# A change to a kernel

A Trainium2 kernel in Tile. Each change is traced through the code before it is run; then its result is given, and at the end why.

## The kernel

This version passes the check below.

~~~python
from collections import deque
from contextlib import ExitStack
import concourse.bass as bass
import concourse.tile as tile
from concourse import mybir
from concourse.bass import ts
from concourse._compat import with_exitstack
F32 = mybir.dt.float32
F32R = mybir.dt.float32r
U8 = mybir.dt.uint8
AF = mybir.ActivationFunctionType
ALU = mybir.AluOpType
PSUM = bass.MemoryType.PSUM
@with_exitstack
def lstm_ffn(ctx: ExitStack, tc: tile.TileContext, x, cond, wx_d, wh_d, b_d, k0_d, k1_d, k2_d, s0_d, s1_d, s2_d, out):
    nc = tc.nc
    P = 128
    N, T, D = x.shape
    H = cond.shape[1]
    G = 4 * H
    NQ = 4
    HQ = H // NQ
    F0 = k0_d.shape[1]
    F1 = k1_d.shape[1]
    FC0, FC1 = F0 // P, F1 // P
    SB = 16
    NB = T // SB
    TB = SB * N
    SH = 4
    GATES = (3, 0, 1, 2)
    AHEAD = 10
    X_STEPS = 21
    FIRST_CHORE = 3
    W2_STEP = 24
    WARM_UP = 8
    const = ctx.enter_context(tc.tile_pool(name="const", bufs=1))
    xpool = ctx.enter_context(tc.tile_pool(name="x", bufs=4))
    gpool = ctx.enter_context(tc.tile_pool(name="xg", bufs=26))
    apool = ctx.enter_context(tc.tile_pool(name="act", bufs=24))
    hpool = ctx.enter_context(tc.tile_pool(name="hist", bufs=2))
    cell = ctx.enter_context(tc.tile_pool(name="cell", bufs=2))
    upool = ctx.enter_context(tc.tile_pool(name="bits", bufs=4))
    ps_g = ctx.enter_context(tc.tile_pool(name="ps_g", bufs=1, space=PSUM))
    ps_f = ctx.enter_context(tc.tile_pool(name="ps_f", bufs=4, space=PSUM))
    ps_o = ctx.enter_context(tc.tile_pool(name="ps_o", bufs=2, space=PSUM))
    ctx.enter_context(tc.manual_schedule())
    def act(shape, dtype, name):
        return apool.tile(shape, dtype, tag="act", name=name)
    xq = {}
    def load_x(i, half, engines, part=slice(0, SB // 2)):
        if part.start == 0:
            xq[i, half] = xpool.tile([P, SB // 2, HQ], F32, tag="x", name=f"x{i}_{half}")
        t0 = i * SB + half * (SB // 2)
        for q in range(NQ):
            engines[q % len(engines)].dma_start(
                out=xq[i, half][q * N : (q + 1) * N, part],
                in_=x[:, t0 + part.start : t0 + part.stop, ts(q, HQ)],
            )
    bias_tile = const.tile([P, 352], F32, name="bias")
    bias = bias_tile[:, : 5 * HQ].rearrange("p (g j) -> p g j", g=5)
    wh = const.tile([P, 2, G], F32, name="wh")
    wx = const.tile([P, 2, G], F32, name="wx")
    w0 = const.tile([P, 2, F0], F32R, name="w0")
    w1 = const.tile([P, FC0, F1], F32R, name="w1")
    w2 = const.tile([P, 2, FC1, P], F32R, name="w2")
    warm = const.tile([P, 40], F32, name="warm")
    nc.vector.memset(warm, 0.0)
    idle = const.tile([P, 512], mybir.dt.bfloat16, name="idle")
    nc.vector.memset(idle, 0.0)
    def rows(t, q):
        return t[q * 32 : (q + 1) * 32]
    def load_gates(t, w_d, slots, engines, chunks=slice(0, 2)):
        w_rows = w_d.rearrange("(p b) g -> p b g", b=2)
        s0, n, g0 = slots[0], len(slots), GATES[slots[0]]
        for engine, half in zip(engines, (slice(0, P // 2), slice(P // 2, P))):
            engine.dma_start(
                out=t[half, chunks, s0 * H : (s0 + n) * H], in_=w_rows[half, chunks, g0 * H : (g0 + n) * H]
            )
    load_x(0, 0, [nc.sync, nc.scalar], slice(0, SB // 4))
    for k in range(2):
        load_gates(wx, wx_d, (2, 3), [nc.sync, nc.scalar], slice(k, k + 1))
    load_x(0, 0, [nc.sync, nc.scalar], slice(SB // 4, SB // 2))
    b_rows = b_d.rearrange("(g q j) -> q g j", g=4, q=NQ)
    for q in range(NQ):
        nc.gpsimd.dma_start(out=rows(bias, q)[:, 1:], in_=b_rows[q].partition_broadcast(N))
    nc.gpsimd.tensor_copy(bias[:, 0], bias[:, 4])
    for slot in range(2):
        load_gates(wx, wx_d, (slot,), [nc.sync, nc.scalar])
    load_x(0, 1, [nc.sync, nc.scalar])
    load_gates(wh, wh_d, (0,), [nc.sync, nc.scalar])
    load_gates(wh, wh_d, (1, 2, 3), [nc.sync, nc.scalar])
    nc.scalar.activation(warm[:, 1:2], warm[:, :1], AF.Sigmoid)
    h_first = const.tile([P, HQ], F32, name="h_first")
    nc.gpsimd.dma_start(out=h_first, in_=cond.rearrange("n (q j) -> q n j", q=NQ))
    scales = []
    for i, s_d in enumerate((s0_d, s1_d, s2_d)):
        s = const.tile([P, 1], F32, name=f"s{i}")
        nc.gpsimd.dma_start(out=s, in_=s_d.partition_broadcast(P))
        scales.append(s)
    load_x(1, 0, [nc.sync])
    load_x(1, 1, [nc.sync])
    k0_rows = k0_d.rearrange("(s p b) g -> s p b g", s=2, b=2)
    k0_bits = []
    for i in range(2):
        t = act([P, 2, F0], U8, f"k0_{i}")
        nc.sync.dma_start(out=t, in_=k0_rows[i])
        k0_bits.append(t)
    sgn2, nsgn2, nsgn = [], [], []
    for i, s in enumerate(scales[:2]):
        g2 = const.tile([P, 1], F32, name=f"sgn2_{i}")
        nc.gpsimd.tensor_scalar(g2, s, 0.0, 4.0, ALU.is_ge, ALU.mult)
        nc.gpsimd.tensor_scalar(g2, g2, -2.0, 0.0, ALU.add, ALU.add)
        gn2 = const.tile([P, 1], F32, name=f"nsgn2_{i}")
        nc.gpsimd.tensor_scalar(gn2, g2, -1.0, 0.0, ALU.mult, ALU.add)
        gn = const.tile([P, 1], F32, name=f"nsgn_{i}")
        nc.gpsimd.tensor_scalar(gn, g2, -0.5, 0.0, ALU.mult, ALU.add)
        sgn2.append(g2)
        nsgn2.append(gn2)
        nsgn.append(gn)
    total = const.tile([P, 1], F32, name="total")
    nc.gpsimd.tensor_tensor(total, scales[0], sgn2[0], ALU.mult)
    nc.gpsimd.tensor_tensor(total, total, scales[1], ALU.mult)
    nc.gpsimd.tensor_tensor(total, total, sgn2[1], ALU.mult)
    nc.gpsimd.tensor_tensor(total, total, scales[2], ALU.mult)
    minus1 = const.tile([P, 1], F32, name="minus1")
    nc.gpsimd.memset(minus1, -1.0)
    k1_rows = k1_d.rearrange("(k p) f -> k p f", p=P)
    k2_rows = k2_d.rearrange("(k p) f -> p k f", p=P)
    bits = {}
    def load_bits(i):
        if i >= FC0 + 2:
            return
        t = bits[i] = upool.tile([P, 1024], U8, tag="bits", name=f"bits{i}")
        if i < FC0:
            nc.sync.dma_start(out=t, in_=k1_rows[i])
        else:
            nc.sync.dma_start(out=t.rearrange("p (k f) -> p k f", k=4), in_=k2_rows[:, ts(i - FC0, 4), :])
    def make_w0(k, half):
        cols = ts(half, F0 // 2)
        tmp = act([P, F0 // 2], F32, f"w0t{k}{half}")
        nc.scalar.activation(tmp, k0_bits[0][:, k, cols], AF.Identity, scale=sgn2[0])
        return lambda: nc.vector.scalar_tensor_tensor(
            w0[:, k, cols], k0_bits[1][:, k, cols], nsgn2[0], tmp, ALU.mult, ALU.add
        )
    def make_w1(k):
        nc.scalar.activation(w1[:, k, :], bits[k], AF.Identity, bias=nsgn[1], scale=sgn2[1])
        load_bits(4 + k)
    def make_w2(k, m):
        nc.scalar.activation(
            w2[:, m, ts(k, 4)].rearrange("p k (q j) -> p k q j", q=NQ),
            bits[FC0 + k].rearrange("p (k q m j) -> p m k q j", k=4, q=NQ, m=2)[:, m],
            AF.Identity,
            bias=minus1,
            scale=2.0,
        )
    xT = {}
    def turn_x(i, half, part=slice(0, SB // 2)):
        if part.start == 0:
            xT[i, half] = act([P, SB // 2, 2, N], F32, f"xT{i}_{half}")
        nc.vector.transpose(
            xT[i, half][:, part], xq[i, half][:, part].rearrange("p t (j b) -> p t b j", b=2)
        )
    wx_q = wx.rearrange("p k (g q j) -> p k q g j", g=4, q=NQ)
    wh_q = wh.rearrange("p k (g q j) -> p k q g j", g=4, q=NQ)
    xg = {}
    load = [0]
    def x_part(p, t, k, slots, start):
        i, s = divmod(t, SB // 2)
        for q in range(NQ):
            nc.tensor.matmul(
                p[q * N : (q + 1) * N, t % 2, slots],
                xT[i // 2, i % 2][:, s, k, :],
                wx_q[:, k, q, slots],
                start=start,
                stop=False,
                skip_group_check=True,
            )
    def x_bank(t):
        return ps_f.tile([P, 2, 4, HQ], F32, tag="pf", name=f"px{t}")
    def evict_x(p, t):
        xg[t] = gpool.tile([P, 2, 4 * HQ], F32, tag="xg", name=f"xg{t}")
        b = bias[:, :4].rearrange("p g j -> p (g j)").unsqueeze(1).to_broadcast([P, 2, 4 * HQ])
        load[0] += 1
        nc.vector.tensor_tensor(xg[t], p.rearrange("p t g j -> p t (g j)"), b, ALU.add)
    def next_x(half):
        if half < 2 * NB:
            load[0] += 1
            turn_x(*divmod(half, 2))
            if half + 4 < 2 * NB:
                load_x(*divmod(half + 4, 2), [nc.sync])
    def x_products(t0, t1):
        for t in range(t0, t1, 2):
            p = x_bank(t)
            for s in range(2):
                for k in range(2):
                    x_part(p, t + s, k, slice(0, 4), s == 0 and k == 0)
                    if s == 1 and k == 1:
                        evict_x(p, t)
                        half, left = divmod(t + 2, SB // 2)
                        if left == SB // 4:
                            next_x(half + 1)
                    yield 2
    hist, hparts = {}, {}
    gates = [ps_g.tile([P, n, HQ], F32, tag=f"gates{n}", name=f"gates{n}") for n in (3, 1)]
    def gates_from_h(t, hT):
        for g, slots in zip(gates, (slice(0, 3), slice(3, 4))):
            for k in range(2):
                for q in range(NQ):
                    nc.tensor.matmul(
                        g[q * N : (q + 1) * N],
                        hT[:, k, :],
                        wh_q[:, k, q, slots],
                        start=False,
                        stop=(k == 1),
                        skip_group_check=True,
                    )
    def gates_from_x(t):
        x_t = xg[t // 2 * 2][:, t % 2].rearrange("p (g j) -> p g j", g=4)
        nc.scalar.copy(gates[0], x_t[:, :3])
        nc.scalar.copy(gates[1], x_t[:, 3:])
    def cell_step(t, c):
        sig = cell.tile([P, 3, HQ], F32, tag="sig", name=f"sig{t}")
        cand = cell.tile([P, HQ], F32, tag="cand", name=f"cand{t}")
        nc.scalar.activation(sig[:, 0:2, :], gates[0][:, 1:3], AF.Sigmoid)
        nc.scalar.activation(cand, gates[0][:, 0], AF.Tanh)
        nc.scalar.activation(sig[:, 2, :], gates[1][:, 0], AF.Sigmoid)
        kept = cell.tile([P, HQ], F32, tag="kept", name=f"kept{t}")
        nc.vector.tensor_mul(kept, sig[:, 1, :], c)
        new = cell.tile([P, HQ], F32, tag="new", name=f"new{t}")
        nc.vector.tensor_mul(new, sig[:, 0, :], cand)
        c = cell.tile([P, HQ], F32, tag="c", name=f"c{t}")
        nc.vector.tensor_add(c, kept, new)
        th = cell.tile([P, HQ], F32, tag="th", name=f"th{t}")
        nc.scalar.activation(th, c, AF.Tanh)
        h = cell.tile([P, HQ], F32, tag="h", name=f"h{t}")
        nc.vector.tensor_mul(
            h.rearrange("p (b j) -> p j b", b=2),
            sig[:, 2, :].rearrange("p (j b) -> p j b", b=2),
            th.rearrange("p (j b) -> p j b", b=2),
        )
        i, s = divmod(t, SH)
        if s == 0:
            hist[i] = hpool.tile([P, 2, SH * N], F32, tag="hist", name=f"hist{i}")
        hT = hist[i][:, :, ts(s, N)]
        nc.vector.transpose(hT, h.rearrange("p (b j) -> p b j", b=2))
        if t + 1 < T:
            gates_from_x(t + 1)
        return c, hT
    def split_h(i):
        b, s = divmod(i, SB // SH)
        if s == 0:
            hparts[b] = (
                hpool.tile([P, 2, TB], F32R, tag="hhi", name=f"hhi{b}"),
                hpool.tile([P, 2, TB], F32R, tag="hlo", name=f"hlo{b}"),
            )
        hi, lo = (p[:, :, ts(s, SH * N)] for p in hparts[b])
        full = hist.pop(i)
        nc.scalar.copy(hi, full)
        nc.vector.tensor_tensor(lo, full, hi, ALU.subtract)
    def evict(p, name):
        hi, lo = act([P, TB], F32R, f"{name}h"), act([P, TB], F32R, f"{name}l")
        nc.scalar.activation(hi, p, AF.Relu)
        nc.vector.scalar_tensor_tensor(lo, p, 0.0, hi, ALU.max, ALU.subtract)
        return hi, lo
    def output(b, po):
        for half in range(2):
            o = act([P, SB // 2, 2, 32], F32, f"o{b}_{half}")
            for m in range(2):
                nc.vector.transpose(
                    o[:, :, m, :], po[m][:, ts(half, TB // 2)].rearrange("p (t n) -> p t n", n=N)
                )
                yield
            o = o.rearrange("p t m j -> p t (m j)")
            nc.vector.scalar_tensor_tensor(o, o, total, xq[b, half], ALU.mult, ALU.add)
            store(b, half, o, [nc.sync])
            yield
    def store(b, half, o, engines):
        t0 = b * SB + half * (SB // 2)
        for q in range(NQ):
            engines[q % len(engines)].dma_start(
                out=out[:, t0 : t0 + SB // 2, ts(q, HQ)], in_=o[q * N : (q + 1) * N]
            )
    def last_output(b, po, m, os):
        for half in range(2):
            if m == 0:
                os.append(act([P, SB // 2, 2, 32], F32, f"o{b}_{half}"))
            nc.vector.transpose(
                os[half][:, :, m, :], po[m][:, ts(half, TB // 2)].rearrange("p (t n) -> p t n", n=N)
            )
            o, res = os[half][:, :, m, :], xq[b, half][:, :, ts(m, 32)]
            if m == 0:
                nc.scalar.activation(o, o, AF.Identity, scale=total)
                nc.gpsimd.tensor_tensor(o, o, res, ALU.add)
            else:
                nc.vector.scalar_tensor_tensor(o, o, total, res, ALU.mult, ALU.add)
                store(b, half, os[half].rearrange("p t m j -> p t (m j)"), [nc.sync, nc.scalar])
    def ffn_block(b):
        hi, lo = hparts.pop(b)
        a0 = []
        for m in range(FC0):
            p = ps_f.tile([P, TB], F32, tag="pf", name=f"p0_{b}_{m}")
            for n, (k, a) in enumerate(((0, hi), (0, lo), (1, hi), (1, lo))):
                nc.tensor.matmul(p, w0[:, k, ts(m, P)], a[:, k, :], start=(n == 0), stop=(n == 3))
                if n < 3:
                    yield 1
            a0.append(evict(p, f"a0_{b}_{m}"))
            yield 1
        for half in range(2):
            load_x(b, half, [nc.sync])
        po = [ps_o.tile([P, TB], F32, tag="po", name=f"po{b}_{m}") for m in range(2)]
        a1, os = {}, []
        def layer2(pairs):
            for m, k in pairs:
                for n in range(2):
                    nc.tensor.matmul(
                        po[m], w2[:, m, k], a1[k][n], start=(k == 0 and n == 0), stop=(k == FC1 - 1 and n == 1)
                    )
                    yield 1
                if k == FC1 - 1 and b == NB - 1:
                    last_output(b, po, m, os)
        p1 = {}
        order = [(m, k) for ks in (range(0, 6), range(6, FC0)) for m in (0, 1) for k in ks]
        order += [(m, k) for m in range(2, FC1) for k in range(FC0)]
        for m, k in order:
            if k == 0:
                p1[m] = ps_f.tile([P, TB], F32, tag="pf", name=f"p1_{b}_{m}")
            for n in range(2):
                nc.tensor.matmul(
                    p1[m],
                    w1[:, k, ts(m, P)],
                    a0[k][n],
                    start=(k == 0 and n == 0),
                    stop=(k == FC0 - 1 and n == 1),
                )
                if not (k == FC0 - 1 and n == 1):
                    yield 1
            if k == FC0 - 1:
                a1[m] = evict(p1.pop(m), f"a1_{b}_{m}")
                yield 1
                if m >= 2 and m < FC1 - 1:
                    yield from layer2([(0, m - 2), (1, m - 2)])
        last = FC1 - 1
        yield from layer2([(0, last - 2), (0, last - 1), (1, last - 2)])
        yield from layer2([(0, last), (1, last - 1), (1, last)])
        if b < NB - 1:
            outputs.append(output(b, po))
    outputs = deque()
    p_idle = ps_f.tile([P, TB], F32, tag="pf", name="p_idle")
    for g in gates:
        g = g.rearrange("p g j -> p (g j)")
        nc.tensor.matmul(g, idle[:, :P], idle[:, : g.shape[1]], start=True, stop=True)
    for n in range(WARM_UP):
        nc.tensor.matmul(p_idle, idle[:, :P], idle, start=True, stop=True)
    turn_x(0, 0, slice(0, SB // 4))
    turn_x(0, 0, slice(SB // 4, SB // 2))
    for i in range(4):
        load_bits(i)
    for half in range(2):
        load_x(2, half, [nc.sync])
    hT = const.tile([P, 2, N], F32, name="hT_first")
    c = cell.tile([P, HQ], F32, tag="c", name="c_first")
    nc.vector.memset(c, 0.0)
    banks = [x_bank(t) for t in range(0, SB // 2, 2)]
    late, early = slice(0, 2), slice(2, 4)
    for k, t in [(k, t) for t0 in (0, SB // 4) for k in range(2) for t in range(t0, t0 + SB // 4)]:
        x_part(banks[t // 2], t, k, early, t % 2 == 0 and k == 0)
    for t in range(SB // 2):
        for k in range(2):
            x_part(banks[t // 2], t, k, late, False)
        if t % 2:
            evict_x(banks[t // 2], t - 1)
        if t == 1:
            turn_x(0, 1)
    nc.vector.transpose(hT, h_first.rearrange("p (j b) -> p b j", b=2))
    for _ in x_products(SB // 2, AHEAD):
        pass
    gates_from_x(0)
    def ffn():
        for b in range(NB):
            yield from ffn_block(b)
    chores = deque()
    chores += [lambda k=k, h=h: make_w0(k, h) for k in range(2) for h in range(2)]
    chores += [lambda k=k: make_w1(k) for k in range(FC0)]
    chores2 = deque(lambda k=k, m=m: make_w2(k, m) for k in range(2) for m in range(2))
    splits, w0_parts = deque(), deque()
    work = x_products(AHEAD, T)
    total_x = (T - AHEAD) * 4
    total_ffn = (NB - 1) * (4 * FC0 + 2 * FC0 * FC1 + 4 * FC1)
    done = 0
    for t in range(T):
        load[0] = 0
        gates_from_h(t, hT)
        c, hT = cell_step(t, c)
        if t % SH == SH - 1:
            splits.append(t // SH)
        if outputs and next(outputs[0], "end") == "end":
            outputs.popleft()
        if t == X_STEPS:
            work, done = ffn(), 0
        goal = (t + 1) * total_x // X_STEPS if t < X_STEPS else (t + 1 - X_STEPS) * total_ffn // (T - X_STEPS)
        while done < goal:
            done += next(work)
        if t == X_STEPS - 1:
            next(work, None)
        if splits and (load[0] < 2 or t >= X_STEPS or t == SH * splits[0] + 2 * SH - 1):
            split_h(splits.popleft())
        else:
            if t >= FIRST_CHORE and chores:
                part = chores.popleft()()
                if part is not None:
                    w0_parts.append(part)
            elif t >= W2_STEP and chores2:
                chores2.popleft()()
            if w0_parts and load[0] < 2:
                w0_parts.popleft()()
    for n, _ in enumerate(work):
        if outputs and n % 4 == 0 and next(outputs[0], "end") == "end":
            outputs.popleft()
_INS = [
    "x", "cond_1024", "L0_cond_Wx", "L0_cond_Wh", "L0_cond_b",
    "L0_ffn_k0", "L0_ffn_k1", "L0_ffn_k2", "L0_ffn_s0", "L0_ffn_s1", "L0_ffn_s2",
]
def kernel(**inputs):
    import numpy as _np
    import concourse.bacc as _bacc
    import concourse.tile as _tile
    from concourse import mybir as _mybir
    from concourse.bass_utils import run_bass_kernel_spmd as _run
    nc = _bacc.Bacc("TRN2", target_bir_lowering=False, num_devices=1)
    arrays, args = {}, []
    for name in _INS:
        a = _np.ascontiguousarray(inputs[name])
        arrays[f"in_{name}_dram"] = a
        args.append(nc.dram_tensor(f"in_{name}_dram", a.shape, _mybir.dt.from_np(a.dtype), kind="ExternalInput").ap())
    x = inputs["x"]
    args.append(nc.dram_tensor("out_dram", x.shape, _mybir.dt.float32, kind="ExternalOutput").ap())
    with _tile.TileContext(nc) as tc:
        lstm_ffn(tc, *args)
    r = _run(nc, [arrays], core_ids=[0])
    return r.results[0]["out_dram"]
~~~

## The check

Each version is built for the chip and then run in the instruction-level simulator with its race detector on. The run must end, and the outputs must be finite and agree with the reference within bounds. A version can fail by a data race, a semaphore race, a deadlock, NaN or inf, wrong values, a read of memory that it has not written, or a refusal by the build. The simulator fills memory that was never written with NaN and refuses most reads of bytes that still belong to an earlier tile. Tile gives a tile its slot at its first write; tiles of one tag take their slots in the order in which the code first writes them, while other ready work may be reordered; a deadlock over slots is found when the kernel is built.

## Change 1, to the kernel above

~~~diff
--- before.py
+++ after.py
@@ -164,6 +164,7 @@
     wh_q = wh.rearrange("p k (g q j) -> p k q g j", g=4, q=NQ)
     xg = {}
     load = [0]
+    turns = deque()
     def x_part(p, t, k, slots, start):
         i, s = divmod(t, SB // 2)
         for q in range(NQ):
@@ -197,8 +198,10 @@
                     if s == 1 and k == 1:
                         evict_x(p, t)
                         half, left = divmod(t + 2, SB // 2)
-                        if left == SB // 4:
-                            next_x(half + 1)
+                        if left == 2 and half + 1 < 2 * NB:
+                            turns.append(half + 1)
+                        if left == 6 and turns:
+                            next_x(turns.popleft())
                     yield 2
     hist, hparts = {}, {}
     gates = [ps_g.tile([P, n, HQ], F32, tag=f"gates{n}", name=f"gates{n}") for n in (3, 1)]
@@ -402,6 +405,8 @@
             done += next(work)
         if t == X_STEPS - 1:
             next(work, None)
+        if turns and load[0] < 2:
+            next_x(turns.popleft())
         if splits and (load[0] < 2 or t >= X_STEPS or t == SH * splits[0] + 2 * SH - 1):
             split_h(splits.popleft())
         else:
~~~

### Trace

1. Hunks.
 - Hunk 1 adds a Python `deque` named `turns`, with no memory behind it.
 - Hunk 2: in `x_products`, half+1 is queued at `left == 2` and `next_x` runs at `left == 6`, instead of at `left == 4`. This touches `xT` (tag act), `xq` (tag x) and `load[0]`.
 - Hunk 3: after each step's products, `next_x(turns.popleft())` runs if `load[0] < 2`. It stands before the tests of `load[0]` that gate `split_h` and `w0_parts`.

2. Sizes. N=32 (four quarters fill 128 partitions), so TB=512. T is not printed. With 26 xg slots, about ten tiles freed by step 21 and T a multiple of 16, T=64 fits and a larger T does not. Take T=64, NB=4, FC0=FC1=8.

3. Is `xT` written before `x_part` reads it? Half h+1 is first read at t=8h+8. It is queued at t=8h and popped at the latest by `if left == 6 and turns`, at t=8h+4. Half 2 is queued at t=8, in the prelude `x_products(SB // 2, AHEAD)`, and popped by the loop. Half 8 is barred by `half + 1 < 2 * NB`. Every turn precedes its reads, in FIFO order.

4. Slots. `next_x` still turns `xq` half h before it loads half h+4 into tag x (4 slots), so that order holds. Act tiles before the FFN: 2 k0, 8 xT, 4 w0t = 14 of 24, so a swap between xT and w0t blocks nothing there.

5. What does the moved `load[0] += 1` do to its consumers? The goal is `(t + 1) * 216 // 21`. An eviction falls at each 8 units, number e at x-time 8+2e. Evictions finished after t=0..20: 1,2,3,5,6,7,9,10,11,12,14,15,16,18,19,20,21,23,24,25,27.

6. Turns under the new rule. Queued: half 2 before the loop, then halves 3..7 at e=4,8,12,16,20. The inner pop is tried at e=2,6,10,14,18,22,26.
 - t0: one eviction, then the loop pops half 2, load 2.
 - t3: e4,e5, load 2. t4: e6 pops half 3, load 2.
 - t6: e8,e9, load 2. t7: e10 pops half 4, load 2.
 - t9, t12, t15: one eviction each, then the loop pops 5, 6, 7, load 2.
 - t10, t13, t17, t20: two evictions, load 2.
 Load is below 2 at the gates only at t=1,2,5,8,11,14,16,18,19.

7. `split_h`: splits are appended at t=3,7,11,15,19 and run at t=5,8,11,16,19. Each is no later than its forced step 4i+7, so `hparts[0]` is complete and the two hist slots are safe.

8. `w0_parts`: a pop needs the else branch (no split this step) and `load[0] < 2`. Chores add parts at t=3,4,6,7, in order (0,0),(0,1),(1,0),(1,1). The low-load steps from t=5:
 - t5 split 0; t8 split 1; t11 split 2.
 - t14: splits empty, pop (0,0).
 - t16: split 3.
 - t18: pop (0,1).
 - t19: split 4.
 - t20: load 2, no pop.
 Two parts, (1,0) and (1,1), remain after t=20.

9. Check of the count against the old code: its loads below 2 fall at t=1,2,4,5,7,8,9,11,12,14,15,18,19, with splits at 4,7,11. Pops then come at t=5,8,9,12, and all four are done long before 21. The method agrees with the passing version.

10. At t=21 `work, done = ffn(), 0`, and the goal is 576//43 = 13. The loop `while done < goal` emits 13 matmuls before the gate at the foot of the step. `for n, (k, a) in enumerate(((0, hi), (0, lo), (1, hi), (1, lo)))` makes the third one read `w0[:, 1, ts(0, P)]`. The only writer of those bytes is part (1,0), the `scalar_tensor_tensor` into `w0[:, k, cols]`; its chore at t=6 wrote only `tmp`. That part is popped at the end of t=21, after the read in program order.

11. Could scheduling mend this? Dependencies follow traced order, so the later write of `w0[:, 1]` is a write after read and is kept behind the matmul. `w0` is a const tile of its own, so its unwritten bytes are the simulator's NaN. The weights of k=1 enter `p0_0_0`, and also m=1..3 within those 13 matmuls.

12. Remaining places: w1 chores end at t=18 and w2 chores start at 24; neither is later than its reads by this change. The moved reads of `xq` keep their writers.

13. Weighing: the turn of x itself is sound, but the extra load starves the deferred w0 writes. Layer 0 is then forecast to read half of `w0` before anything has written it, on every schedule. The unwritten read ranks first.

Verdict before the run: it reads memory that it has not written, or goes out of bounds (chance of passing: 4 in 100).

### Result

The version read memory that it had not written, or went out of bounds.

~~~text
RuntimeError: Attempt to read data for sbuf tensor w0_90 (id: 9) accessed memory that's uninitialized
~~~

## Trying a fix

Step 10 found this fault. The message's `w0_90` (id: 9) is the const tile `w0`, read from step 21 on while parts (1,0) and (1,1) are still queued by the count of step 8. A repair must write both before `ffn()` starts; a drain there does so whatever the loads are.

~~~diff
--- before.py
+++ after.py
@@ -400,4 +400,6 @@
             outputs.popleft()
         if t == X_STEPS:
+            while w0_parts:
+                w0_parts.popleft()()
             work, done = ffn(), 0
         goal = (t + 1) * total_x // X_STEPS if t < X_STEPS else (t + 1 - X_STEPS) * total_ffn // (T - X_STEPS)
~~~

The four chores that queue w0 parts run by t=7, so the drain at t=21 finds (1,0) and (1,1) and traces both writes before the first layer-0 matmul. Their `tmp` tiles are held no longer than before, and the 14 act tiles fit the 24 slots. The w1 chores end at t=18 and `split_h(3)` runs at t=16. The turns keep their new places. A hidden second fault is the remaining risk, and it looks small. Chance of passing: 93 in 100.

The patched version passed the check.

The run confirms that the drain before `ffn()` removes the unwritten read; the patched version was not run on a chip. It cures the fault: all four writes are traced before layer 0, whatever the loads. The change stays whole. The spreading of the `w0` writes is given up in part: by the counts two of them run back to back on VectorE at t=21, whatever `load[0]` says. The try was too strict in "must write both before `ffn()` starts": each part has only to be traced before the first matmul that reads it, and by the counts part (1,1) is first read by m=4 in step 22. The counts still rest on inferred sizes.

## Why change 1 failed

A write traced after a read cannot supply it, because Tile takes dependencies from the traced order. Before the change no line forced the parts out ahead of `ffn()`: only enough light steps did, with pops at t=5, 8, 9 and 12. On a chip the early matmul would multiply by whatever the SBUF held. Not run.

The trace in hindsight. The verdict before the run was right. Steps 6 to 8 and 10 decided it: the light steps, the two pops and the early read recount correctly.

Step 11 is false in "also m=1..3 within those 13 matmuls": each m takes four matmuls, so 13 cover m=0, 1, 2 and only the first of m=3, which uses k=0. The k=1 weights therefore enter m=0, 1 and 2 in that step. Step 13 overstates in "read half of `w0`": part (1,0) is written at the foot of t=21 and part (1,1) at the foot of t=22, after 26 matmuls, so by these counts only the k=1 blocks of m=0, 1, 2, 4 and 5 would be read unwritten. The finding does not depend on either.

T=64 and FC0=FC1=8 in step 2 were inferred, since the input shapes are not printed. The message confirms the tensor and that it was unwritten; it settles neither the exact matmul nor the turn order of step 3. The pass of the patched version fits that order and the slot count of step 4, but proves no single count.

To carry over. When a change moves work that raises a load counter, recount every later gate on that counter step by step, and check that each deferred write gated by it is traced before the first instruction that reads its bytes.
